# A change to a kernel

A Trainium2 kernel in raw Bass. Each change is traced through the code before it is run; then its result is given, and at the end why.

## The kernel

This version passes the check below. Parts that the changes do not touch are left out, as marked.

~~~python
from contextlib import ExitStack
import concourse.bass as bass
import concourse.mybir as mybir
from concourse.alu_op_type import AluOpType as ALU
F32 = mybir.dt.float32
F32R = mybir.dt.float32r
F16 = mybir.dt.float16
U32 = mybir.dt.uint32
I32 = mybir.dt.int32
ACT = mybir.ActivationFunctionType
AX_X = mybir.AxisListType.X
P = 128
# ... lines 13 to 16 left out
def program(nc, x, ctx_1024, g_xattn, g_ffn, r0_w, sg0, su0, sd0, eg0, eu0, ed0,
            Wq, bq, Wk, bk, Wv, bv, Wo, bo, r1_w, wg1, wu1, wd1, swg1, swu1, swd1, out):
    B, S, H = x.shape
    KEYS = ctx_1024.shape[1]
    TOK = B * S
    TILES = TOK // P
    TPB = S // P
    assert H == P and S == 512 and B == 4
    CH, CW = 15, 35
    COLS = CH * CW
    PAD = COLS - S
    HALF = (KEYS + 1) // 2
    LOWER = KEYS - HALF
    FIRST_ROWS, DIST_ROWS = 24, 40
    KROWS = 64 + DIST_ROWS
    SLOTS = HALF + CH - 1
    MEET = HALF - 1
    FIRST_SLOT = [0, 64]
    LSLOT = 64 + SLOTS + 1
    MIRROR = 2 * 64 + LOWER - 1
    CTX_PARTS = [(0, slice(0, 32)), (64, slice(HALF, HALF + 32)), (32, slice(32, HALF)), (96, slice(HALF + 32, KEYS))]
    LANE = LSLOT * CW
    ON_LANE = SLOTS * CW
    assert 2 * HALF - KEYS in (0, 1) and HALF <= DIST_ROWS and 16 * B == 64
    def lanes(d, b):
        return slice(64 * d + 16 * b, 64 * d + 16 * b + CH)
# ... lines 43 to 45 left out
    E1, I1 = wg1.shape[0], wg1.shape[1]
    assert P == 2 * I0 and E0 == 64 and E1 <= 32
    EXPERTS = [E0, E1]
    CHUNKS = TOK // 512
    GROUPS = [1 + E0 // 2, -(-I1 * (E1 + 1) // P)]
    PEEL, BODY, REST = 3, 4, 2
    LOOPS = [(n - PEEL - REST) // BODY for n in GROUPS]
    SHARED = [1, I1 // P]
    assert SHARED[0] < PEEL and SHARED[1] < PEEL
    assert all(PEEL + BODY * t + REST == n for n, t in zip(GROUPS, LOOPS)) and PEEL % 2 == 1
    ROUTE1_TILES = [slice(0, TILES - TPB), slice(TILES - TPB, TILES), slice(0, TILES)]
    ROUTE1_BEFORE = {2: [(0, 0), (1, 0), (2, 1), (2, 2)], 3: [(2, 3)], 4: [(2, 4)], 5: [(2, 5)]}
    SPLIT_AT = 2
    PATH_AT, PREP = 22, 4
# ... lines 60 to 65 stand in the diff
    RCOLS = RHEADS * KEYS
    RCH = -(-RCOLS // P)
    PAIR = 2
    UNITS, UPB = TILES // PAIR, TPB // PAIR
    UTOK = PAIR * P
    assert RROWS == RHEADS * HD and RCOLS <= 512 and 2 * UTOK <= 512 and 2 * RHEADS <= RROWS
    CHUNK_ROWS = [min(P, RCOLS - P * c) for c in range(RCH)]
    CHUNK_HEADS = [(c, i) for c in range(RCH) for i in range(P * c // KEYS, (P * c + CHUNK_ROWS[c] - 1) // KEYS + 1)]
    def pieces(first, last):
        found = []
        while first < last:
            n = min(last, (first // I1 + 1) * I1) - first
            found.append((first // I1 - 1, first % I1, n))
# ... lines 79 to 81 left out
    with ctx:
# ... lines 83 to 88 left out
        ps = [bank_quad[:, r, :] for r in range(RG)]
        ps += [ctx.enter_context(nc.psum_tensor(f"bank{i}", [P, 512], F32)) for i in (4, 5)]
        ps += [bank_pair[:, r, :] for r in range(2)]
        scr_d = nc.dram_tensor("scr_d", (B, CH, LSLOT, CW), F32).ap()
        scr_one = nc.dram_tensor("scr_one", (TOK,), F32).ap()
        scr_w1 = nc.dram_tensor("scr_w1", (GROUPS[1], P, WIDE), F32).ap()
        scr_mask = [nc.dram_tensor("scr_mask0", (E0 // 2, B, 2, S), F32).ap(),
                    nc.dram_tensor("scr_mask1", (E1, TOK), F32).ap()]
        scr_on = nc.dram_tensor("scr_on", (2, B, CH + 1, SLOTS, CW), F32).ap()
# ... lines 98 to 116 left out
        iota_e = sb("iota_e", [P, E1])
# ... lines 118 to 120 left out
        TABLE = 2 + 2 * CH
        CORNER, BASE, UP_VALID, LEFT_VALID = 0, 1, 2, 2 + CH
# ... lines 123 to 127 left out
        meet_pick = sb("meet_pick", [P, 2, CH, B])
# ... lines 129 to 133 left out
        w_hi = sb("w_hi", [P, 2, WIDE], F32R)
        w_lo = sb("w_lo", [P, 2, WIDE], F32R)
        prep_in = sb("prep_in", [P, PREP, WIDE])
        prep_out = sb("prep_out", [P, 2, WIDE])
        router = [sb("router0", [P, E0]), sb("router1", [P, E1])]
        act_hi = sb("act_hi", [P, 2, 512], F32R)
        act_lo = sb("act_lo", [P, 2, 512], F32R)
# ... lines 141 to 156 left out
        router1_rows = sb("router1_rows", [E1, P])
# ... lines 158 to 170 left out
        def view(shape, dt=F32):
# ... lines 172 to 177 left out
            assert mark[0] <= ARENA
# ... lines 179 to 191 left out
        dl = view([SLOTS, CW])
        rst = view([SLOTS + 1, CW + 1])
        MST = 16
        assert SLOTS - MST <= MEET
        mst = view([MST, CW])
        lg = view([SLOTS + 1, 2, CW], F16)
        mark[0] = 0
        pmask = view([B, COLS + PAD])
        qex = view([SLOTS + 1, CW + 1])
        pair = view([SLOTS + 1, CW], F16)
        thr = view([SLOTS + 1, CW], F16)
        ent = view([SLOTS + 1, CW], F16)
        on = view([SLOTS, CW])
        PIECE, AHEAD = 4, 16
        PIECES = [(SLOTS - PIECE * (g + 1), SLOTS - PIECE * g) for g in range(SLOTS // PIECE - 1)]
        PIECES.append((0, PIECES[-1][0]))
        ON_PARTS = [(25, SLOTS), (13, 25), (0, 13)]
        ON_PIECES = [1 + [p[0] for p in PIECES].index(first) for first, last in ON_PARTS]
        mark[0] = 0
        mask = view([2, TOK])
        act_s = view([2, 512])
        act_a = view([2, 512])
        yT = view([CHUNKS, 512])
# ... lines 215 to 223 left out
        hit = [view([TILES, E1]) for c in range(2)]
# ... lines 225 to 277 left out
        FF = [dict((n, sem(f"ff{f}_{n}")) for n in (
            "whi", "wlo", "gate", "up", "silu", "t", "act", "ahi", "alo", "down", "yT", "back")) for f in range(2)]
# ... lines 280 to 287 left out
        def products(f, u):
            return u - CHUNKS * SHARED[f]
# ... lines 290 to 299 left out
        s_zero = sem("scratch_zeroed")
# ... lines 301 to 320 left out
        s_blank = sem("lanes_blank")
# ... lines 322 to 334 left out
        s_path = [sem(f"path_rows{d}") for d in range(2)]
        s_xa = sem("aligned_sum")
        s_upd = sem("x_updated")
        s_out = sem("out_stored")
        x_t = x.rearrange("b (q p) h -> b p q h", p=P)
        out_t = out.rearrange("b (q p) h -> b p q h", p=P)
        def at(t, offset, ap):
            return bass.AP(tensor=t.tensor, offset=t.offset + offset, ap=ap)
        def sl(b):
            return slice(S * b, S * (b + 1))
        def wait_low(engine, k, b):
            pool_before = POOL_LOW * min(max(k - 1, 0), 2)
            if k in (1, 2) and b < POOL_LOW:
# ... lines 348 to 353 stand in the diff
            return ps[(b, b % 2, b % 2, max(b - 1, 0))[k]]
        def score_bank(j):
            return bank_quad[:, 2 * (j % 3) - 2:2 * (j % 3)] if j < 7 and j % 3 else bank_pair
        def dist_bank(b):
            return ps[B + b]
        def logit_bank(f, b):
            E = EXPERTS[f]
            bank, col = (2 + b % 2, 0) if f == 0 else (3, b * TPB * E)
            return ps[bank][:, col:col + TPB * E].rearrange("p (t e) -> p t e", e=E)
        def prep_rows(first, last):
            found = []
            for m, (shared, experts) in enumerate(((swg1, wg1), (swu1, wu1))):
                if first < I1:
                    n = min(last, I1) - first
                    found.append((slice(0, n), m, shared[first:first + n, :]))
                if last > I1:
                    n = max(first, I1)
                    found.append((slice(n - first, last - first), m, experts.rearrange("e i h -> (e i) h")[n - I1:last - I1, :]))
            return found
        def store_dist(engine, d, b, first, last, stored):
            rows = slice(64 * d + first, 64 * d + last)
            engine.dma_start(at(scr_d[b], rows.start * CW, [[CW, last - first], [LANE + CW, CH], [1, CW]]),
                             d2[rows, b, :].rearrange("i (c w) -> i c w", w=CW)).then_inc(stored, 16)
        def load_lanes(engine, d, b, first, last, loaded):
            engine.dma_start(dl[lanes(d, b), first:last].rearrange("c s w -> c (s w)"),
                             scr_d[b, :, FIRST_SLOT[d] + first:FIRST_SLOT[d] + last].rearrange("c s w -> c (s w)")).then_inc(loaded, 16)
# ... lines 380 to 384 left out
        def later_lanes(engine, d):
# ... lines 386 to 388 left out
            for b in range(B):
                load_lanes(engine, d, b, FIRST_ROWS, SLOTS, s_dld2)
        def lanes_laid(engine):
            engine.wait_ge(s_dld, 16 * 2 * B)
        def store_path(engine, part, d):
# ... lines 394 to 397 left out
            if d == 1:
                first, last = SLOTS - last, SLOTS - first
            engine.dma_start(scr_on[d, :, :, first:last, :].rearrange("b c s w -> (b c) (s w)"),
                             on[64 * d:64 * (d + 1), first:last].rearrange("c s w -> c (s w)")).then_inc(s_onst[d], 16)
        def load_path(engine, part, d):
# ... lines 403 to 405 left out
            at_cell = first * CW if d == 0 else (SLOTS - last) * CW - (CH - 1) * lane
            for b in range(B):
                cells = pmask[row:row + last - first, b, PAD * (1 - d):PAD * (1 - d) + COLS].rearrange("i (c w) -> i c w", w=CW)
                engine.dma_start(cells, at(scr_on[d, b], at_cell, [[CW, last - first], [lane, CH], [1, CW]])).then_inc(s_path[d], 16)
        def cells(engine, g, done):
            s0, s1 = PIECES[g]
            for d in range(2):
                half = slice(64 * d, 64 * (d + 1))
                out_half = on[half, s0:s1, :] if d == 0 else on[half, SLOTS - s1:SLOTS - s0, :][:, ::-1, ::-1]
                engine.tensor_tensor(out_half, ent[half, s0:s1, :], qex[half, s0:s1, 1:CW + 1], ALU.subtract).then_inc(done, 1)
        def load_prep(engine, g, r0, r1):
            j = g % PREP
            if g >= PREP:
                engine.wait_ge(s_pt, g - PREP + 1)
# ... lines 420 to 427 stand in the diff
                at_row += n
        def prep_span(g):
            return P * g, min(P * (g + 1), I1 * (E1 + 1))
        block = ctx.enter_context(nc.Block())
        POOL_CONST = 27
        @block.sync
        def _(sp):
            for b in range(B):
                sp.dma_start(x_res[:, TPB * b:TPB * (b + 1), :], x_t[b]).then_inc(s_x[b], 16)
            sp.dma_start(gates[:, 0:2], g_xattn.partition_broadcast(P)).then_inc(s_gate, 16)
            sp.dma_start(gates[:, 2:4], g_ffn.partition_broadcast(P)).then_inc(s_gate, 16)
            sp.dma_start(router[0][:], r0_w).then_inc(s_rw[0], 16)
            for m, w in enumerate((Wq, Wk, Wv, Wo)):
                sp.dma_start(w4[:, m, :], w).then_inc(s_aw, 16)
            for m, v in enumerate((bq, bk)):
                sp.dma_start(bias2[:, m:m + 1], v.rearrange("(p o) -> p o", o=1)).then_inc(s_aw, 16)
            sp.dma_start(bv_row[:], bv.rearrange("(o p) -> o p", o=1)).then_inc(s_aw, 16)
            sp.dma_start(bo_all[:], bo.partition_broadcast(P)).then_inc(s_aw, 16)
# ... lines 446 to 451 stand in the diff
                sp.dma_start(w_raw[k * I0 // 2:(k + 1) * I0 // 2, 0, DOWN:DOWN + P],
                             sd0[k * I0 // 2:(k + 1) * I0 // 2]).then_inc(FF_RAW[0][0], 16)
            def raw0(g, j):
                r = bass.ds(g - 1, 1)
                dst = w_raw[:, j, 0:DOWN].rearrange("p (m k i) -> p m k i", m=2, k=2)
                for m, w in enumerate((eg0, eu0)):
                    src = w.rearrange("(k r) h i -> r h k i", k=2)[r].rearrange("a h k i -> (a h) k i")
                    sp.dma_start(dst[:, m], src).then_inc(FF_RAW[0][j], 16)
                for k in range(2):
                    src = ed0[32 * k:32 * (k + 1)][r].rearrange("a i h -> (a i) h")
                    sp.dma_start(w_raw[I0 * k:I0 * (k + 1), j, DOWN:DOWN + P], src).then_inc(FF_RAW[0][j], 16)
# ... lines 463 to 473 stand in the diff
                for d in range(2):
                    store_dist(sp, d, b, 0, FIRST_ROWS, s_dst[b])
                if b >= 1:
                    sp.wait_ge(s_dst[b - 1], 32)
                    for d in range(2):
                        load_lanes(sp, d, b - 1, 0, FIRST_ROWS, s_dld)
            sp.wait_ge(s_dst[B - 1], 32)
            for d in range(2):
                load_lanes(sp, d, B - 1, 0, FIRST_ROWS, s_dld)
            later_rows(sp, 0)
            later_lanes(sp, 0)
            for g in range(PREP, GROUPS[1]):
# ... lines 486 to 494 left out
            def mask0(g, j, chunks, loaded):
                for k in range(2):
                    row = scr_mask[0][bass.ds(g - 1, 1), chunks, k, :].rearrange("a b s -> (a b) s")
                    dst = mask[I0 * k:I0 * (k + 1), j, S * chunks.start:S * chunks.stop].rearrange("p (b s) -> p b s", s=S)
# ... lines 499 to 501 left out
            def mask1(g, j, shared=(True, False)):
                parts = pieces(P * g, min(P * (g + 1), I1 * (E1 + 1)))
# ... lines 504 to 506 left out
                at_row = 0
                for e, i, n in parts:
                    if (e < 0) in shared:
                        row = scr_one if e < 0 else scr_mask[1][e]
                        sp.dma_start(mask[at_row:at_row + n, j, :], row.partition_broadcast(n)).then_inc(FF_MASK[1][j], 16)
                    at_row += n
# ... lines 513 to 517 left out
            def store_masks1():
                sp.wait_ge(s_wt, B + 1)
                for q in range(P // 32):
                    dst = at(scr_mask[1], 32 * q, [[TOK, E1], [P, TILES], [1, 32]])
                    sp.dma_start(dst, wT[1][32 * q:32 * q + E1]).then_inc(s_mst[B], 16)
            sp.wait_ge(s_upd, B)
            store_masks0(0)
            for b in range(B):
# ... lines 526 to 528 left out
                mask0(1, 1, slice(b, b + 1), s_mask1[b])
            mask0(2, 0, slice(0, B), FF_MASK[0][0])
            with sp.Fori(0, (GROUPS[0] - PEEL) // 2) as t:
                for jj in range(2):
# ... lines 533 to 535 left out
                    sp.wait_ge(FF[0]["act"], CHUNKS * (g - 1))
                    mask0(g, j, slice(0, B), FF_MASK[0][j])
            for j in range(2):
                sp.wait_ge(s_pst[j], 16 * ((GROUPS[1] + 1 - j) // 2))
            sp.wait_ge(FF[0]["wlo"], GROUPS[0])
# ... lines 541 to 550 left out
            for g in range(3, GROUPS[1]):
# ... lines 552 to 554 left out
                if g >= 4:
                    sp.wait_ge(FF[1]["act"], CHUNKS * (g - 1))
# ... lines 557 to 562 left out
        def _(pool):
# ... lines 564 to 568 left out
            nc.gpsimd.iota(iota_e[:], pattern=[[1, E1]], base=0, channel_multiplier=0,
# ... lines 570 to 591 left out
            nc.gpsimd.affine_select(out=meet_pick[:], in_=minus_ones[:, 0:2 * CH * B].rearrange("p (d c b) -> p d c b", d=2, c=CH),
                                    compare_op=ALU.is_equal, fill=0.0, base=0,
                                    pattern=[[-64, 2], [-1, CH], [-16, B]], channel_multiplier=1).then_inc(s_pool, 1)
# ... lines 595 to 601 left out
            def lane_constants(rows, first, left_from):
                nc.gpsimd.affine_select(out=by_lane[rows, CORNER:CORNER + 1], in_=rst[rows, 0, 0:1], compare_op=ALU.is_ge, fill=0.0,
                                        base=-first - 1, pattern=[[0, 1]], channel_multiplier=1).then_inc(s_pool, 1)
                nc.gpsimd.iota(by_lane[rows, BASE:BASE + 1], pattern=[[0, 1]], base=-CW * first - (S - 1 if first else 0),
                               channel_multiplier=CW, allow_small_or_imprecise_dtypes=True).then_inc(s_pool, 1)
                for col, base in ((UP_VALID, first), (LEFT_VALID, left_from)):
                    nc.gpsimd.affine_select(out=by_lane[rows, col:col + CH], in_=ones[rows, 0:CH], compare_op=ALU.is_ge, fill=1e6,
                                            base=-base, pattern=[[-1, CH]], channel_multiplier=1).then_inc(s_pool, 1)
            lane_constants(slice(0, 32), 16, 17)
            pool.wait_ge(s_pool, 22)
            lane_constants(slice(0, 16), 0, 0)
# ... lines 613 to 617 left out
            def normalise(k, b):
                pool.wait_ge(s_rstd, B * k + b + 1)
                for t in range(TPB * b + ND, TPB * (b + 1)):
                    nc.gpsimd.tensor_scalar(xn[:, t, :], x_res[:, t, :], mv[:, t, 0:1], rstd[:, 3, t:t + 1],
                                            ALU.subtract, ALU.mult).then_inc(s_xnp, 1)
# ... lines 623 to 640 left out
            def attention():
                pool.wait_ge(s_aw, 16 * 8)
                pool.wait_ge(s_tg, 1)
                nc.gpsimd.tensor_scalar(bo_all[:], bo_all[:], tgate[:, 1:2], None, ALU.mult).then_inc(s_gbo, 1)
# ... lines 645 to 649 left out
            def route0(b):
                tiles = slice(TPB * b, TPB * (b + 1))
                pool.wait_ge(s_rcp, b + 1)
                nc.gpsimd.tensor_tensor(rest[0][:, tiles, :], aff[0][:, tiles, :], rest[0][:, tiles, :],
                                        ALU.subtract).then_inc(s_dif, 1)
                pool.wait_ge(s_dif, b + 1)
                for k in range(2):
                    ins = nc.gpsimd.tensor_tensor(wsel[0][:, b, TPB * k:TPB * (k + 1), :], rest[0][:, tiles, 32 * k:32 * (k + 1)],
                                                  rsum[:, 2, tiles].unsqueeze(2).broadcast_to([P, TPB, 32]), ALU.mult)
                ins.then_inc(s_sel, 1)
            def feed_forward(f):
                def unit(g, k):
                    u = CHUNKS * g + k
# ... lines 663 to 669 stand in the diff
                        for b in range(B):
                            route0(b)
                    unit(u // CHUNKS, u % CHUNKS)
                with pool.Fori(0, LOOPS[f]) as t:
                    for u in range(BODY * CHUNKS):
                        unit(BODY * t + PEEL + u // CHUNKS, u % CHUNKS)
                for u in range(CHUNKS * (GROUPS[f] - REST), CHUNKS * GROUPS[f]):
                    unit(u // CHUNKS, u % CHUNKS)
            norm(1)
            feed_forward(0)
            norm(2)
            attention()
# ... lines 682 to 684 left out
        def _(act):
            def context():
                act.wait_ge(s_ct, 1)
                turned = ps[6].rearrange("p (b r) -> p b r", b=B)
                nc.scalar.activation(ctxT_neg[:, :, 0:64], turned[:, :, 0:64], ACT.Copy, scale=-2.0)
                nc.scalar.activation(ctxT_neg[:, :, 64:KROWS], turned[:, :, MIRROR - KROWS + 1:MIRROR - 64 + 1][:, :, ::-1],
                                     ACT.Copy, scale=-2.0).then_inc(s_ctn, 1)
                for first, rows in ((0, slice(0, HALF)), (HALF, slice(64, 64 + LOWER))):
                    n = rows.stop - rows.start
                    nc.scalar.activation(ctxT[:, :, first:first + n], turned[:, :, rows], ACT.Copy).then_inc(s_ctn, 1)
            def lane_tables():
                act.wait_ge(s_lt, 1)
                nc.scalar.activation(lane_table[:], ps[7][:, 0:TABLE + B], ACT.Copy).then_inc(s_lc, 1)
                nc.scalar.activation(rst[:, 0, 0:1], ps[7][:, CORNER:CORNER + 1], ACT.Copy).then_inc(s_lane, 1)
            def root(k, b):
                act.wait_ge(s_bn, B * k + b + 1)
                tiles = slice(TPB * b, TPB * (b + 1))
                nc.scalar.activation(std[:, tiles], veps[:, tiles], ACT.Sqrt).then_inc(s_std, 1)
            def high(k, b):
                act.wait_ge(s_xt, B * k + b + 1)
                bank = turn_bank(k, b)
                if k == 0:
                    nc.scalar.activation(xT0[:, b, :], bank[:], ACT.Copy).then_inc(s_xhi, 1)
# ... lines 708 to 710 left out
                else:
                    if k >= 1:
                        nc.scalar.activation(xT[:, sl(b)], bank[:], ACT.Copy).then_inc(s_xT, 1)
                    nc.scalar.activation(xn_hi[:, sl(b)], bank[:], ACT.Copy).then_inc(s_xhi, 1)
# ... lines 715 to 752 left out
            nc.scalar.activation(dl, ones[:, 0:CW].unsqueeze(1).broadcast_to([P, SLOTS, CW]), ACT.Copy, scale=0.0).then_inc(s_blank, 1)
# ... lines 754 to 759 left out
            nc.scalar.activation(wq_hi[:], w4[:, 0, :], ACT.Copy)
# ... lines 761 to 763 left out
            nc.scalar.activation(ctxT4[:], ctxT[:].unsqueeze(2).broadcast_to([P, B, RHEADS, KEYS]), ACT.Copy).then_inc(s_c4, 1)
            later_rows(act, 1)
            act.wait_ge(s_khi, 1)
            def split_first(f):
                for g in range(2):
                    act.wait_ge(FF_RAW[f][g], 16 * RAW_DMAS[f])
                    nc.scalar.activation(w_hi[:, g, :], w_raw[:, g, :], ACT.Copy).then_inc(FF[f]["whi"], 1)
            def attention_zeros():
                def zeros(tile, n):
                    flat = tile.rearrange("p (n c) -> p n c", c=P)
                    nc.scalar.activation(flat, ones[:].unsqueeze(1).broadcast_to([P, n, P]), ACT.Copy, scale=0.0).then_inc(s_az, 1)
# ... lines 775 to 777 left out
            def value_block(c, i):
                rows = slice(0, CHUNK_ROWS[c])
# ... lines 780 to 782 left out
                nc.scalar.activation(vbd[rows, :, c, :, HD * i:HD * (i + 1)],
                                     ps[1 + c][rows].rearrange("p (b r i d) -> p b r i d", b=B, r=RG, i=RHEADS)[:, :, :, i, :],
                                     ACT.Copy, scale=key_head[rows, c, HD * i:HD * i + 1]).then_inc(s_vb, 1)
            split_first(0)
            for g in range(GROUPS[1]):
# ... lines 788 to 790 left out
                nc.scalar.activation(prep_out[:, g % 2, :], ps[7][:, 0:WIDE], ACT.Copy).then_inc(s_pout, 1)
                if g == GROUPS[1] - 1 - PREP:
                    nc.scalar.activation(prep_in[:, g % PREP].rearrange("p (n c) -> p n c", c=P),
                                         ones[:].unsqueeze(1).broadcast_to([P, 3, P]), ACT.Copy, scale=0.0).then_inc(s_pzero, 1)
# ... lines 795 to 800 left out
                if 2 <= g < 2 + RHEADS:
# ... lines 802 to 805 left out
                    for k_all, k_head in ((kT_hi, kbd_hi), (kT_lo, kbd_lo)):
                        ins = nc.scalar.activation(k_head[:, :, h, :], k_all[:].bitcast(F32).rearrange("p (b k) -> p b k", b=B),
                                                   ACT.Copy, scale=rowmask[:, h:h + 1])
                    ins.then_inc(s_kbd, 1)
                    nc.scalar.activation(head_minus[:, h, :], ones[:, 0:KEYS], ACT.Copy,
# ... lines 811 to 814 left out
                    store_path(act, 0, 1)
                    load_path(act, 0, 1)
            act.wait_ge(s_rt, 1)
            nc.scalar.activation(router[1][:], ps[6][:, 0:E1], ACT.Copy).then_inc(s_r1, 1)
            for part in range(1, len(ON_PARTS)):
                store_path(act, part, 1)
                load_path(act, part, 1)
            def scores0(b):
                act.wait_ge(s_logit, b + 1)
                nc.scalar.activation(aff[0][:, TPB * b:TPB * (b + 1), :], logit_bank(0, b), ACT.Sigmoid).then_inc(s_score, 1)
            def exp1(part):
                act.wait_ge(s_rsub, part + 1)
                nc.scalar.activation(rest[1][:, ROUTE1_TILES[part], :], rest[1][:, ROUTE1_TILES[part], :], ACT.Exp).then_inc(s_rexp, 1)
# ... lines 828 to 838 stand in the diff
                        act.wait_ge(FF[f]["down"], CHUNKS * g)
                        act.wait_ge(FF_RAW[f][1 - j], load)
                        nc.scalar.activation(w_hi[:, 1 - j, :], w_raw[:, 1 - j, :], ACT.Copy).then_inc(FF[f]["whi"], 1)
                    act.wait_ge(FF[f]["gate"], u + 1)
                    if isinstance(g, int) and 2 <= u < CHUNKS * SHARED[f] + 2:
# ... lines 844 to 850 stand in the diff
                    for k in range(CHUNKS):
                        if f == 1 and g == 0 and k == 2:
                            high(3, B - 1)
                            exp1(0)
                            exp1(1)
                        unit(g, k, g % 2, raw_loaded(f, g + 1) if g >= 1 else None)
                with act.Fori(0, LOOPS[f]) as t:
                    for i in range(BODY):
                        for k in range(CHUNKS):
                            unit(BODY * t + PEEL + i, k, (PEEL + i) % 2, raw_loaded(f, PEEL + i + 1) + raw_loaded(f, 0) * (BODY // 2) * t)
                for g in range(GROUPS[f] - REST, GROUPS[f]):
                    for k in range(CHUNKS):
                        unit(g, k, g % 2, raw_loaded(f, g + 1) if g + 1 < GROUPS[f] else None)
                hi(units - 1, 1)
                for n in range(CHUNKS):
                    act.wait_ge(FF[f]["down"], units - CHUNKS + n + 1)
                    nc.scalar.activation(yT[:, n, :], ps[n][:], ACT.Copy).then_inc(FF[f]["yT"], 1)
            def attention():
                def exp(u, c):
                    n = RCH * u + c
                    rows = slice(0, CHUNK_ROWS[c])
# ... lines 872 to 874 left out
                    nc.scalar.activation(expT[rows, c], bank_quad[rows, :, 0:UTOK], ACT.Exp, scale=float(HD) ** -0.5).then_inc(s_exp, 1)
                def copy_sums(u):
# ... lines 877 to 879 left out
                    nc.scalar.activation(av_sums[:, u % 2].rearrange("p d t -> p (d t)"), ps[4][:], ACT.Copy).then_inc(s_nd, 1)
                def copy_most(u):
# ... lines 882 to 884 left out
                    nc.scalar.activation(mostT[:, u % 2, :], ps[5][:, UTOK:2 * UTOK], ACT.Copy).then_inc(s_mc, 1)
# ... lines 886 to 910 left out
        def _(pe):
# ... lines 912 to 957 left out
            def project_values(c, b):
                pe.wait_ge(s_c4, 1)
                pe.wait_ge(s_sq, B)
                rows = CHUNK_ROWS[c]
                out_b = ps[1 + c][0:rows, P * b:P * (b + 1)]
                keys = ctxT4[:, b].rearrange("p i k -> p (i k)")[:, P * c:P * c + rows]
                nc.tensor.matmul(out_b, keys, w4[:, 2, :], start=True, stop=False)
                nc.tensor.matmul(out_b, ones[0:1, 0:rows], bv_row[:], start=False, stop=True).then_inc(s_vp, 1)
            def meet(c):
# ... lines 967 to 971 left out
                nc.tensor.matmul(sums[:, S - first - n:S - first], meet_pick[:, 1, c, :], mst[:, (MEET + c) % MST, 0:n][:, ::-1],
                                 start=False, stop=c == CH - 1, skip_group_check=True).then_inc(s_meet, 1)
            loads = [0] * PREP
            for g in range(GROUPS[1]):
                j = g % PREP
                r0, r1 = prep_span(g)
                loads[j] += 16 * (len(prep_rows(r0, r1)) + len(pieces(r0, r1)))
# ... lines 979 to 994 left out
            nc.tensor.transpose(ps[6][:, 0:E1], router1_rows[:], ident[0:E1, 0:E1]).then_inc(s_rt, 1)
# ... lines 996 to 1000 left out
            rows = slice(0, 64 + LOWER)
            for b in range(B):
                for q in range(TPB):
                    mm = nc.tensor.matmul(ps[4 + b][:, P * q:P * (q + 1)], pmask[rows, b, PAD + P * q:PAD + P * (q + 1)],
                                          ctx_sb[rows, b, :], start=True, stop=True)
# ... lines 1006 to 1010 left out
            def query(n):
# ... lines 1012 to 1015 left out
                tok = slice(512 * n, 512 * (n + 1))
                three_pass(query_bank(n)[:], wq_hi[:], wq_lo[:], xn_hi[:, tok], xn_lo[:, tok]).then_inc(s_qp, 1)
            def logits(f, b):
# ... lines 1019 to 1021 left out
                for q in range(TPB):
                    tok = slice(S * b + P * q, S * b + P * (q + 1))
# ... lines 1024 to 1033 left out
            def attention():
                pe.wait_ge(s_kbd, RHEADS)
                pe.wait_ge(s_hm, RHEADS)
                def group(r):
                    return slice(RROWS * r, RROWS * (r + 1))
                def scores(j):
                    i, half = j // 2, j % 2
                    b, tok = i // TPB, slice(P * i, P * (i + 1))
# ... lines 1042 to 1044 left out
                    for n, (q_all, k_all) in enumerate(((xn_hi, kbd_hi), (xn_lo, kbd_hi), (xn_hi, kbd_lo))):
                        for r in range(2):
                            rows = group(2 * half + r)
                            mm = nc.tensor.matmul(score_bank(j)[:, r, 0:RCOLS], q_all[rows, tok],
                                                  k_all[rows, b].rearrange("p h k -> p (h k)"), start=n == 0, stop=n == 2)
# ... lines 1050 to 1056 left out
                def scores_by_key(u, c):
                    n, rows_out = RCH * u + c, CHUNK_ROWS[c]
                    b, tok = u // UPB, slice(UTOK * u, UTOK * (u + 1))
# ... lines 1060 to 1065 left out
                    for m, (k_all, q_all) in enumerate(((kbd_hi, xn_hi), (kbd_hi, xn_lo), (kbd_lo, xn_hi), (head_minus, mostT))):
                        if m == RG - 1 and c == 0:
                            pe.wait_ge(s_mc, u + 1)
                        for r in range(RG):
                            rows = group(r)
                            keys = k_all[rows] if k_all is head_minus else k_all[rows, b]
                            right = mostT[rows, u % 2] if q_all is mostT else q_all[rows, tok]
# ... lines 1073 to 1114 left out
                    ahead(4 * u + 10)
                values(UNITS - 1, 2)
                project(UNITS - 2)
                pe.wait_ge(s_r1, 1)
                logits(1, 0)
                turn(3, B - 2)
                logits(1, 1)
            def feed_forward(f):
                units = CHUNKS * GROUPS[f]
                def gate_up(g, k, j):
                    u = CHUNKS * g + k
                    if k == 0:
                        pe.wait_ge(FF[f]["wlo"], g + 1)
# ... lines 1128 to 1135 stand in the diff
                               xn_hi[:, tok], xn_lo[:, tok]).then_inc(FF[f]["up"], 1)
# ... lines 1137 to 1147 stand in the diff
                    turn(1, 0)
                    turn(1, 1)
                    logits(0, 0)
                    turn(1, 2)
                    logits(0, 1)
                    turn(1, 3)
                    logits(0, 2)
                    logits(0, B - 1)
                for k in range(2):
                    wait_low(pe, 2 * f + 1, k)
                    if f == 1 and k == 0:
                        pe.wait_ge(s_nd, UNITS)
# ... lines 1160 to 1170 left out
                for u in range(2, CHUNKS * PEEL):
                    if u < CHUNKS:
# ... lines 1173 to 1177 left out
                    gate_up(u // CHUNKS, u % CHUNKS, u // CHUNKS % 2)
                    down(u - 2, (u - 2) % CHUNKS, (u - 2) // CHUNKS % 2)
                with pe.Fori(0, LOOPS[f]) as t:
                    for i in range(BODY):
                        g, j = BODY * t + PEEL + i, (PEEL + i) % 2
                        for k in range(CHUNKS):
                            gate_up(g, k, j)
                            down(CHUNKS * g + k - 2, (k + 2) % CHUNKS, j if k >= 2 else 1 - j)
                for u in range(CHUNKS * (GROUPS[f] - REST), units):
                    gate_up(u // CHUNKS, u % CHUNKS, u // CHUNKS % 2)
                    down(u - 2, (u - 2) % CHUNKS, (u - 2) // CHUNKS % 2)
                def back(n):
                    if n == 0:
                        pe.wait_ge(FF[f]["silu"], units)
# ... lines 1192 to 1200 left out
                for n in range(1, CHUNKS):
# ... lines 1202 to 1207 left out
        def _(dve):
# ... lines 1209 to 1217 left out
            def rsqrt(b, part):
                tiles = slice(TPB * b, TPB * (b + 1))
                if part == 0:
# ... lines 1221 to 1226 left out
                    done(nc.vector.tensor_scalar(rstd[:, 0, tiles].bitcast(I32), veps[:, tiles].bitcast(I32), -0.5, ROOT_OVER,
                                                 ALU.mult, ALU.add))
                else:
                    settle()
                    done(nc.vector.tensor_tensor(rstd[:, 1, tiles], rstd[:, 0, tiles], rstd[:, 0, tiles], ALU.mult))
                    settle()
                    done(nc.vector.scalar_tensor_tensor(rstd[:, 2, tiles], rstd[:, 1, tiles], -0.5, veps[:, tiles],
                                                        ALU.mult, ALU.mult))
                    settle()
                    last = nc.vector.scalar_tensor_tensor(rstd[:, 3 if part == 3 else 0, tiles], rstd[:, 2, tiles], 1.5,
                                                          rstd[:, 0, tiles], ALU.add, ALU.mult)
# ... lines 1238 to 1241 left out
            def normalise(k, b):
                dve.wait_ge(s_rstd, B * k + b + 1)
                for t in range(TPB * b, TPB * b + ND):
                    nc.vector.tensor_scalar(xn[:, t, :], x_res[:, t, :], mv[:, t, 0:1], rstd[:, 3, t:t + 1],
                                            ALU.subtract, ALU.mult).then_inc(s_xn, 1)
# ... lines 1247 to 1250 left out
            def update(n, col):
                xb = x_res[:, TPB * n:TPB * (n + 1), :].rearrange("p q h -> p (q h)")
                nc.vector.scalar_tensor_tensor(xb, ps[4 + n][:], tgate[:, col:col + 1], xb, ALU.mult, ALU.add).then_inc(s_upd, 1)
            def query(n):
                dve.wait_ge(s_qhi, n + 1)
                tok = slice(512 * n, 512 * (n + 1))
                nc.vector.scalar_tensor_tensor(xn_lo[:, tok], query_bank(n)[:], bias2[:, 0:1], xn_hi[:, tok].bitcast(F32),
                                               ALU.add, ALU.subtract).then_inc(s_qlo, 1)
            def norm(k, ready):
                for b in range(B + 1):
                    p = b - 1
                    new, old = slice(TPB * b, TPB * (b + 1)), slice(TPB * p, TPB * (p + 1))
                    if b < B:
                        ready(b)
                    if p >= 0:
                        dve.wait_ge(s_std, B * k + p + 1)
                        r0 = done(nc.vector.reciprocal(rstd[:, 0, old], std[:, old]))
# ... lines 1268 to 1272 left out
                    if p >= 0:
                        after(r0)
                        r1 = done(nc.vector.tensor_tensor(rstd[:, 1, old], rstd[:, 0, old], rstd[:, 0, old], ALU.mult))
# ... lines 1276 to 1278 left out
                    if p >= 0:
                        after(r1)
                        r2 = done(nc.vector.scalar_tensor_tensor(rstd[:, 2, old], rstd[:, 1, old], -0.5, veps[:, old],
                                                                 ALU.mult, ALU.mult))
# ... lines 1283 to 1286 left out
                    if p >= 0:
                        after(r2)
                        nc.vector.scalar_tensor_tensor(rstd[:, 3, old], rstd[:, 2, old], 1.5, rstd[:, 0, old],
                                                       ALU.add, ALU.mult).then_inc(s_rstd, 1)
# ... lines 1291 to 1306 left out
            def context():
                dve.wait_ge(s_ctx, 16 * len(CTX_PARTS))
                sq_step = done(nc.vector.tensor_tensor(aasq[:], ctx_sb[:], ctx_sb[:], ALU.mult))
# ... lines 1310 to 1316 left out
            def corrected(b):
                dve.wait_ge(s_root, b + 1)
                rows = slice(0, KROWS)
                inv = done(nc.vector.tensor_scalar(dinv[rows, b, :].bitcast(I32), droot[rows, b, :].bitcast(I32), -1, HALF_OVER,
                                                   ALU.mult, ALU.add))
                inv = done(nc.vector.tensor_tensor(d2[rows, b, 0:S], d2[rows, b, 0:S], droot2[rows, b, :], ALU.subtract))
                after(inv)
                done(nc.vector.tensor_tensor(d2[rows, b, 0:S], d2[rows, b, 0:S], dinv[rows, b, :], ALU.mult))
                settle()
                nc.vector.tensor_tensor(d2[rows, b, 0:S], d2[rows, b, 0:S], droot[rows, b, :], ALU.add).then_inc(s_dist, 1)
# ... lines 1327 to 1331 left out
            minus = done(nc.vector.scalar_tensor_tensor(minus_sum[:], units[:, :, 0, :], -1.0, units[:, :, 1, :],
                                                        ALU.mult, ALU.subtract))
            after(minus)
            nc.vector.tensor_reduce(minus_row[:], minus_sum[:].rearrange("p r h -> p h r"), AX_X, ALU.add).then_inc(s_rm, 1)
            def first_lo(f):
                for g in range(2):
                    dve.wait_ge(FF[f]["whi"], g + 1)
                    nc.vector.tensor_tensor(w_lo[:, g, :], w_raw[:, g, :], w_hi[:, g, :].bitcast(F32),
                                            ALU.subtract).then_inc(FF[f]["wlo"], 1)
            shift = [15] + list(range(CH)) + [31] + list(range(16, 16 + CH))
# ... lines 1342 to 1344 left out
            def left_steps(s):
# ... lines 1346 to 1348 left out
                else:
                    nc.vector.scalar_tensor_tensor(lg[:, s, 0, :], left, valid(LEFT_VALID, s), least, ALU.mult,
                                                   ALU.is_lt).then_inc(s_steps, 1)
            dve.wait_ge(s_lane, 1)
            for s in range(SLOTS):
# ... lines 1354 to 1366 left out
                else:
                    nc.vector.scalar_tensor_tensor(lg[:, s, 1, :], prev[:, 0:CW], valid(UP_VALID, s), prev[:, 1:CW + 1],
                                                   ALU.mult, ALU.is_le)
                dve.wait_ge(s_upper, s + 1)
                nc.vector.tensor_tensor_scan(cur[:, 1:CW + 1], mst[:, s % MST, :], dl[:, s, :], cur[:, 0:1],
# ... lines 1372 to 1374 left out
                if s == CH:
                    done(nc.vector.memset(lg[:, SLOTS, :, :], 0.0))
            dve.wait_ge(s_scan, SLOTS)
            left_steps(SLOTS - 1)
            def thresholds(s0, s1):
                nc.vector.scalar_tensor_tensor(thr[:, s0:s1, :], lg[:, s0:s1, 0, :], 2.0, lg[:, s0 + 1:s1 + 1, 1, :],
                                               ALU.mult, ALU.max)
# ... lines 1382 to 1384 left out
            def meeting():
                dve.wait_ge(s_meet, CH)
# ... lines 1387 to 1391 left out
                dve.wait_ge(s_steps, SLOTS)
                thresholds(SLOTS - AHEAD, SLOTS)
                dve.wait_ge(s_pool, POOL_CONST)
                dve.wait_ge(s_mrep, 1)
                done(nc.vector.tensor_scalar(qex[:, SLOTS, :], lane_columns[:], ps[0][:, 0:1], None, ALU.is_le))
# ... lines 1397 to 1399 left out
            for k in range(SLOTS):
                slot = SLOTS - 1 - k
# ... lines 1402 to 1413 left out
            dve.wait_ge(s_exit, SLOTS)
            for g in range((SLOTS - 2) // PIECE, len(PIECES)):
# ... lines 1416 to 1427 left out
            def route0(b):
                tiles = slice(TPB * b, TPB * (b + 1))
# ... lines 1430 to 1444 left out
            def route1(part, step):
                E = E1
# ... lines 1447 to 1458 left out
                if step == 1:
# ... lines 1460 to 1464 left out
                    done(nc.vector.tensor_tensor(sc, ex, by_tile(2), ALU.mult))
# ... lines 1466 to 1479 left out
                if step == 4:
# ... lines 1481 to 1484 left out
                    done(nc.vector.tensor_tensor(ex, sc, by_tile(2), ALU.mult))
# ... lines 1486 to 1488 left out
                    done(nc.vector.tensor_tensor(wsel[1][:, tiles, 0:E], ex, hits[0], ALU.mult))
# ... lines 1490 to 1493 left out
            def attention():
# ... lines 1495 to 1501 left out
                def split_most(u):
# ... lines 1503 to 1508 left out
                    rows = most_split[:, u % 2].rearrange("p t (r a h) -> p t r a h", r=RG, h=RHEADS)
                    nc.vector.tensor_copy(rows[:, :, :, 0, :], all_heads).then_inc(s_mhi, 1)
                    dve.wait_ge(s_mhi, u + 1)
                    nc.vector.tensor_tensor(rows[:, :, :, 1, :], all_heads, rows[:, :, :, 0, :].bitcast(F32),
                                            ALU.subtract).then_inc(s_msp, 1)
                def invert(u, half):
                    cols = slice(P * half, P * (half + 1))
# ... lines 1516 to 1519 left out
                def normalise_heads(u):
# ... lines 1521 to 1523 left out
                    nc.vector.tensor_tensor(avT[:, u % 2, :], av_sums[:, u % 2, 0], rden[:], ALU.mult).then_inc(s_nrm, 1)
                def add_unit(u):
# ... lines 1526 to 1530 left out
                    nc.vector.scalar_tensor_tensor(xu, ps[5][:, 0:UTOK], tgate[:, 1:2], xu, ALU.mult, ALU.add).then_inc(s_au, 1)
# ... lines 1532 to 1588 left out
                add_unit(UNITS - 1)
                unit_stats(UNITS - 1)
                for part in range(4):
                    rsqrt(B - 1, part)
                normalise(3, B - 1)
            def feed_forward(f):
                def split_lo(g, j):
                    dve.wait_ge(FF[f]["whi"], g + 1)
                    nc.vector.tensor_tensor(w_lo[:, j, :], w_raw[:, j, :], w_hi[:, j, :].bitcast(F32),
                                            ALU.subtract).then_inc(FF[f]["wlo"], 1)
                def unit(g, k, j, half, last=False):
                    u = CHUNKS * g + k
                    i = k % 2
# ... lines 1602 to 1615 stand in the diff
                        dve.wait_ge(FF_MASK[f][j], mask_loaded(half))
# ... lines 1617 to 1623 stand in the diff
                        u = CHUNKS * g + k
                        if f == 0 and u == 0:
                            route0(0)
                            for b in range(1, B):
                                route0(b)
                                turn0(b - 1)
                        if f == 0 and u == 1:
                            turn0(B - 1)
                        if f == 1 and u == 2:
                            low(3, B - 1)
                        if f == 1 and u in ROUTE1_BEFORE:
                            for part, step in ROUTE1_BEFORE[u]:
                                route1(part, step)
                        unit(g, k, g % 2, g // 2)
                with dve.Fori(0, LOOPS[f]) as t:
                    for i in range(BODY):
                        for k in range(CHUNKS):
                            unit(BODY * t + PEEL + i, k, (PEEL + i) % 2, BODY // 2 * t + (PEEL + i) // 2)
                for g in range(GROUPS[f] - REST, GROUPS[f]):
                    for k in range(CHUNKS):
                        unit(g, k, g % 2, g // 2, last=g == GROUPS[f] - 1)
# ... lines 1645 to 1649 left out
            for n in range(CHUNKS):
# ... lines 1651 to 1672 left out
~~~

## The check

Each version is built for the chip and then run in the instruction-level simulator with its race detector on. The run must end, and the outputs must be finite and agree with the reference within bounds. A version can fail by a data race, a semaphore race, a deadlock, NaN or inf, wrong values, a read of memory that it has not written, or a refusal by the build. The simulator fills memory that was never written with NaN and refuses most reads of bytes that still belong to an earlier tile.

## Change 1, to the kernel above

~~~diff
--- before.py
+++ after.py
@@ -60,6 +60,8 @@
     MEET_PARTS, VALUE_AT = {7: range(0, 4), 8: range(4, 8), 9: range(8, 12), 10: range(12, CH)}, 16
     TURN3 = {5: 0, 7: 1}
     UP, DOWN, WIDE = P, 2 * P, 3 * P
+    LAST = slice(32, 64)
+    assert 0 < I1 * (E1 + 1) - P * (GROUPS[1] - 1) <= LAST.start
     HEADS, HD = 16, H // 16
     RG = 4
     RROWS, RHEADS = P // RG, HEADS // RG
@@ -348,6 +350,8 @@
                 engine.wait_ge(s_xlp, pool_before + b + 1)
             else:
                 engine.wait_ge(s_xlo, B * (k - 1) + b + 1 - pool_before - (POOL_LOW if k in (1, 2) else 0))
+        def hidden_rows(f, u):
+            return LAST if f == 1 and isinstance(u, int) and u >= CHUNKS * (GROUPS[1] - 1) else slice(0, P)
         def query_bank(n):
             return ps[4 + n % 2]
         def turn_bank(k, b):
@@ -420,8 +424,10 @@
             if r1 - r0 < P:
                 engine.wait_ge(s_pzero, 1)
             for rows, m, src in prep_rows(r0, r1):
+                if r1 - r0 < P:
+                    rows, m = slice(LAST.start * m + rows.start, LAST.start * m + rows.stop), 0
                 engine.dma_start(prep_in[rows, j, P * m:P * (m + 1)], src).then_inc(s_pin[j], 16)
-            at_row = 0
+            at_row = LAST.start if r1 - r0 < P else 0
             for e, i, n in pieces(r0, r1):
                 wd = swd1 if e < 0 else wd1[e]
                 engine.dma_start(prep_in[:, j, DOWN + at_row:DOWN + at_row + n], wd[:, i:i + n]).then_inc(s_pin[j], 16)
@@ -446,6 +452,11 @@
             sp.dma_start(router1_rows[:], r1_w).then_inc(s_rw[1], 16)
             sp.wait_ge(s_pool, 2)
             sp.dma_start(scr_one.rearrange("(p c) -> p c", c=P), ones[0:TOK // P, :]).then_inc(s_one, 16)
+            sp.wait_ge(s_blank, 1)
+            for first in range(0, LSLOT, SLOTS):
+                n = min(SLOTS, LSLOT - first)
+                sp.dma_start(scr_d[:, :, first:first + n].rearrange("b c s w -> (b c) (s w)"),
+                             dl[0:B * CH, 0:n].rearrange("p s w -> p (s w)")).then_inc(s_zero, 16)
             sp.dma_start(w_raw[:, 0, 0:I0], sg0).then_inc(FF_RAW[0][0], 16)
             sp.dma_start(w_raw[:, 0, UP:UP + I0], su0).then_inc(FF_RAW[0][0], 16)
             for k in range(2):
@@ -463,11 +474,6 @@
             raw0(1, 1)
             for g in range(PREP):
                 load_prep(sp, g, *prep_span(g))
-            sp.wait_ge(s_blank, 1)
-            for first in range(0, LSLOT, SLOTS):
-                n = min(SLOTS, LSLOT - first)
-                sp.dma_start(scr_d[:, :, first:first + n].rearrange("b c s w -> (b c) (s w)"),
-                             dl[0:B * CH, 0:n].rearrange("p s w -> p (s w)")).then_inc(s_zero, 16)
             sp.wait_ge(s_zero, 16 * -(-LSLOT // SLOTS))
             for b in range(B):
                 sp.wait_ge(s_dist, b + 1)
@@ -663,7 +669,10 @@
                     pool.wait_ge(FF[f]["ahi"], u + 1)
                     if not (isinstance(g, int) and u < 2):
                         pool.wait_ge(FF[f]["down"], u - 1)
-                    nc.gpsimd.tensor_tensor(act_lo[:, k % 2, :], act_a[:, k % 2, :], act_hi[:, k % 2, :].bitcast(F32),
+                    rows = hidden_rows(f, u)
+                    if rows == LAST:
+                        pool.wait_ge(FF[f]["alo"], u)
+                    nc.gpsimd.tensor_tensor(act_lo[rows, k % 2, :], act_a[rows, k % 2, :], act_hi[rows, k % 2, :].bitcast(F32),
                                             ALU.subtract).then_inc(FF[f]["alo"], 1)
                 for u in range(CHUNKS * PEEL):
                     if f == 0 and u == 0:
@@ -828,11 +837,12 @@
             def feed_forward(f):
                 units = CHUNKS * GROUPS[f]
                 def hi(u, j):
+                    rows = hidden_rows(f, u)
                     act.wait_ge(FF[f]["act"], u + 1)
                     if not (isinstance(u, int) and u < 2):
                         act.wait_ge(FF[f]["alo"], u - 1)
                         act.wait_ge(FF[f]["down"], u - 1)
-                    nc.scalar.activation(act_hi[:, j, :], act_a[:, j, :], ACT.Copy).then_inc(FF[f]["ahi"], 1)
+                    nc.scalar.activation(act_hi[rows, j, :], act_a[rows, j, :], ACT.Copy).then_inc(FF[f]["ahi"], 1)
                 def unit(g, k, j, load=None):
                     u = CHUNKS * g + k
                     if k == SPLIT_AT and load is not None:
@@ -844,7 +854,8 @@
                         act.wait_ge(FF[f]["act"], u - 1)
                     elif not (isinstance(g, int) and u < 2):
                         act.wait_ge(FF[f]["t"], products(f, u - 1))
-                    nc.scalar.activation(act_s[:, k % 2, :], ps[4 + k % 2][:], ACT.Silu).then_inc(FF[f]["silu"], 1)
+                    rows = hidden_rows(f, u)
+                    nc.scalar.activation(act_s[rows, k % 2, :], ps[4 + k % 2][0:rows.stop - rows.start], ACT.Silu).then_inc(FF[f]["silu"], 1)
                     if not (isinstance(g, int) and u < 1):
                         hi(u - 1, (k + 1) % 2)
                 for g in range(PEEL):
@@ -1128,8 +1139,12 @@
                     if not (isinstance(g, int) and u < 2):
                         pe.wait_ge(FF[f]["silu"], u - 1)
                     tok = slice(512 * k, 512 * (k + 1))
+                    if hidden_rows(f, u) == LAST:
+                        pe.wait_ge(FF[f]["act"], u - 1)
                     three_pass(ps[4 + k % 2][:], w_hi[:, j, 0:P], w_lo[:, j, 0:P],
                                xn_hi[:, tok], xn_lo[:, tok]).then_inc(FF[f]["gate"], 1)
+                    if hidden_rows(f, u) == LAST:
+                        return
                     if not (isinstance(g, int) and u < 2):
                         pe.wait_ge(FF[f]["act"], u - 1)
                     three_pass(ps[6 + k % 2][:], w_hi[:, j, UP:UP + P], w_lo[:, j, UP:UP + P],
@@ -1137,11 +1152,12 @@
                 def down(u, n, j):
                     i = n % 2
                     first, last = isinstance(u, int) and u < CHUNKS, isinstance(u, int) and u >= units - CHUNKS
+                    rows = hidden_rows(f, u)
                     pe.wait_ge(FF[f]["ahi"], u + 1)
-                    nc.tensor.matmul(ps[n][:], w_hi[:, j, DOWN:DOWN + P], act_hi[:, i, :], start=first, stop=False)
-                    nc.tensor.matmul(ps[n][:], w_lo[:, j, DOWN:DOWN + P], act_hi[:, i, :], start=False, stop=False)
+                    nc.tensor.matmul(ps[n][:], w_hi[rows, j, DOWN:DOWN + P], act_hi[rows, i, :], start=first, stop=False)
+                    nc.tensor.matmul(ps[n][:], w_lo[rows, j, DOWN:DOWN + P], act_hi[rows, i, :], start=False, stop=False)
                     pe.wait_ge(FF[f]["alo"], u + 1)
-                    nc.tensor.matmul(ps[n][:], w_hi[:, j, DOWN:DOWN + P], act_lo[:, i, :],
+                    nc.tensor.matmul(ps[n][:], w_hi[rows, j, DOWN:DOWN + P], act_lo[rows, i, :],
                                      start=False, stop=last).then_inc(FF[f]["down"], 1)
                 if f == 0:
                     pe.wait_ge(s_rw[0], 16)
@@ -1602,14 +1618,19 @@
                     early = isinstance(g, int) and u < 2
                     if k == SPLIT_AT and not last and not (isinstance(g, int) and g == 0):
                         split_lo(g + 1, 1 - j)
+                    rows = hidden_rows(f, u)
                     dve.wait_ge(FF[f]["silu"], u + 1)
-                    dve.wait_ge(FF[f]["up"], u + 1)
+                    if rows == LAST:
+                        up = ps[4 + i][rows]
+                    else:
+                        dve.wait_ge(FF[f]["up"], u + 1)
+                        up = ps[6 + i][rows]
                     if isinstance(g, int) and g < SHARED[f]:
                         if not early:
                             dve.wait_ge(FF[f]["alo"], u - 1)
                         nc.vector.tensor_tensor(act_a[:, i, :], act_s[:, i, :], ps[6 + i][:], ALU.mult).then_inc(FF[f]["act"], 1)
                         return
-                    nc.vector.tensor_tensor(ps[6 + i][:], act_s[:, i, :], ps[6 + i][:], ALU.mult).then_inc(FF[f]["t"], 1)
+                    nc.vector.tensor_tensor(up, act_s[rows, i, :], up, ALU.mult).then_inc(FF[f]["t"], 1)
                     if f == 0 and isinstance(g, int) and g == 1:
                         dve.wait_ge(s_mask1[k], 16 * MASK_DMAS)
                     elif k == 0:
@@ -1617,7 +1638,7 @@
                     dve.wait_ge(FF[f]["t"], products(f, u + 1))
                     if not early:
                         dve.wait_ge(FF[f]["alo"], u - 1)
-                    nc.vector.tensor_tensor(act_a[:, i, :], ps[6 + i][:], mask[:, j, 512 * k:512 * (k + 1)],
+                    nc.vector.tensor_tensor(act_a[rows, i, :], up, mask[rows, j, 512 * k:512 * (k + 1)],
                                             ALU.mult).then_inc(FF[f]["act"], 1)
                 for g in range(PEEL):
                     for k in range(CHUNKS):
~~~

### Trace

1. The hunks, in order.
- Constants: `LAST = slice(32, 64)` and an assert on the size of the last ragged group.
- `hidden_rows(f, u)`: rows 32:64 for f = 1 in the last group, otherwise 0:128.
- `load_prep`: for a short group, gate weights go to partitions 0.. and up weights to partitions 32.., both in column block 0; down columns start at DOWN+32.
- SP: the zeroing of `scr_d` from `dl` (`s_blank`, `s_zero`) moves ahead of the `w_raw` and prep loads.
- Pool: `act_lo` narrowed to `rows`, with an extra wait on `alo`.
- ACT: `act_hi` narrowed; Silu reads `ps[4+k%2][0:32]` and writes `act_s[32:64]`.
- PE gate: an extra wait on `act`, then an early return without the up product.
- PE down: K rows 32:64.
- DVE: `up` becomes `ps[4+i][32:64]`, with no wait on `up`; product and mask use rows 32:64.

2. The assert and `hidden_rows`. `GROUPS[1]` is a ceiling, so the remainder n = I1(E1+1) − 128(G−1) is positive. Whether n ≤ 32 depends on shapes from the inputs, which are not printed. For example I1 = 288, E1 = 8 gives 2592 = 20·128 + 32, and G = 21 = 3 + 4·4 + 2 fits the older assert. This stays a small residual risk. Inside a `Fori`, u is not an int, so rows are 0:128; the last group is emitted statically because REST = 2.

3. Prep layout. For the last group `prep_rows` gives `slice(0, n)` for m = 0 and 1. The remap yields partitions 0:n and 32:32+n in columns 0:128. Transposed, columns 0:n of the gate block are gate weights and 32:32+n are up weights. Is the remaining area clean? `engine.wait_ge(s_pzero, 1)` precedes the loads, and ACT zeroes all of `prep_in[:, g % PREP]` at g = G−1−PREP, the same slot. The down piece lands in columns DOWN+32.., so after transposition its rows are 32:32+n. DMA counts are unchanged: two row loads and the same pieces, agreeing with PE's `len(prep_rows) + len(pieces)`. The transposes themselves are in left-out lines 979 to 994; ACT copies the full `ps[7][:, 0:WIDE]`.

4. The moved zeroing. Does SP now wait for something that needs its own later loads? `s_blank` is incremented by ACT on `nc.scalar.activation(dl, ... scale=0.0)`, before the printed `split_first(0)` and the prep loop, the ACT consumers of `w_raw` and prep data. The x, router and attention weights are issued before the moved wait. Lines 715 to 752 of ACT are left out, but no printed earlier step there needs `FF_RAW` or `s_pin`. `sp.wait_ge(s_zero, 16 * ...)` still stands before the first `store_dist`, so the order zero-then-store survives.

5. The gate bank in the last group. Let u0 = 4(G−1). PE at u0 waits silu ≥ u0−1 and act ≥ u0−1, then writes all of `ps[4]`, whose unit u0−2 used it only for Silu. At u0+2 the bank is reused: act ≥ u0+1 means unit u0's in-place product and mask read are complete. At u0+1 and u0+3 the same holds for `ps[5]`. The added wait therefore covers DVE's new use of the bank.

Can it block? PE asks for act of unit u−2 before issuing down(u−2). That act needs silu(u−2), the mask, and alo of unit u−4, whose down was issued long before. The replaced up product asked for the same count. No cycle.

6. Silu. ACT waits gate ≥ u+1 and the t count for unit u−2, so `act_s` is free. Input partitions start at 0 and output at 32. The Trainium skill states no rule against this for ScalarE; the quadrants are aligned and the shapes are both [32, 512]. DVE waits silu ≥ u+1 before touching `ps[4+i]`, so ACT and DVE never share the bank at once, and gate completion follows through ACT.

7. DVE operands. `nc.vector.tensor_tensor(up, act_s[rows...], up, ALU.mult)` has one PSUM and one SBUF input, satisfying the skill's PSUM limit of one tensor input from PSUM. The second instruction waits on t first. Output is fp32. `up` is no longer incremented in the last four units, and the printed DVE wait on it is skipped there.

8. The mask. `mask1` still sets `at_row = 0`, while DVE reads `mask[32:64, j]`. Are these the wrong expert's weights? If the last group's load covers only rows 0:n, rows 32:64 of slot j keep what group G−3 put there, since G−3 and G−1 share parity. Those hidden indices begin at 128(G−3)+32; the last expert begins at 128(G−1)+n−I1. They belong to it if I1 ≥ 224+n, which n ≤ 32 bounds by 256.

What is I1? The mask loop starts at g = 3 and waits act only for `g >= 4`, so slot 1 is first used at g = 3 and slot 0 at g = 2. `ROUTE1_BEFORE` also runs routing up to u = 5, so a masked unit 4 would be awaiting masks ahead of the final routing step. Hence SHARED[1] is 2, and I1 ≥ 256. Rows 32:64 of group G−3 therefore carry expert E1−1's row for all tokens, precisely the row needed. They were fully written and awaited two groups earlier. Columns with zero weights, if n < 32, contribute zero. The suspicion of wrong values closes, subject to left-out lines 504 to 506.

9. `act_a`, `act_hi`, `act_lo`. `act_a` waits alo ≥ u−1; ACT waits act ≥ u+1, alo and down; Pool waits ahi ≥ u+1, down, and all its previous instructions through alo ≥ u. All use rows 32:64, and every row read by the next step is written by the previous one. Pool touches SBUF only.

10. Down. Stationary `w_hi[32:64, j, DOWN:...]` and moving `act_hi[32:64]` both start at partition 32, one 32-row group. The output is still 128 partitions of `ps[n]`, start False, accumulating on bits set since the first group. The three matmuls share one row tile. The previous full-array write to `ps[n]` is four units earlier, with waits between, so the tiling guide's warning about different row tiles is not reached. Attention already uses 32-row groups of fp32r operands.

11. The tail. `back(0)` waits silu ≥ units, but `ps[4]` and `ps[5]` are now read by DVE after Silu. Does `back` overwrite them early? `update` reads `ps[4 + n]`, so back writes there. Back consumes yT, which ACT writes only after `hi(units - 1, 1)`, and that waits act ≥ units. So a wait on yT implies every DVE read is finished; the yT wait itself is in left-out lines 1192 to 1200, and the data need it.

12. Weighing. No certain fault emerges. The riskiest new access is `mask[rows, j, ...]` at rows 32:64; `for g in range(3, GROUPS[1])` with `if g >= 4` fix SHARED[1] at 2 and I1 at 256 or more. Next is DVE's reuse of the gate bank, closed by `pe.wait_ge(FF[f]["act"], u - 1)`. Residual doubt lies in the assert and in unprinted waits on `up`. The forecast is a pass.

Verdict before the run: it passes the check (chance of passing: 80 in 100).

### Result

The version passed the check. It also gave the right result on a Trainium2 chip.

## Why change 1 passed

A near version failed with a data race:

~~~text
RaceCondition: Serialization hazard (Pool instruction with Q7 core 2 reading SBUF partitions 32-47 then Pool instruction with Q7 core 0 reading SBUF partitions 32-47): the earlier instruction is Pool instruction #323 and engine Pool is only synchronized with Pool instructions through #322 when the current instruction issues; two Q7 cores both reading, or both writing, the same 16 SBUF partitions at the same time can corrupt data and hang the Pool engine (seen on trn2 hardware). Make the Pool engine wait for the earlier instruction's completion before it issues the current one.
Earlier instruction:
[cut]
~~~

From that version to this one:

~~~diff
--- before.py
+++ after.py
@@ -671,4 +671,6 @@
                         pool.wait_ge(FF[f]["down"], u - 1)
                     rows = hidden_rows(f, u)
+                    if rows == LAST:
+                        pool.wait_ge(FF[f]["alo"], u)
                     nc.gpsimd.tensor_tensor(act_lo[rows, k % 2, :], act_a[rows, k % 2, :], act_hi[rows, k % 2, :].bitcast(F32),
                                             ALU.subtract).then_inc(FF[f]["alo"], 1)
~~~

The easiest place to break is the Pool queue where the last group begins. `hidden_rows` changes the operands of `nc.gpsimd.tensor_tensor(act_lo[rows, ...])` from partitions 0:128 to 32:64. Q7 cores are counted from an operand's start partition (a settled fact here). In the unit before, partitions 32-47 therefore belong to core 2; in the first narrowed unit they belong to core 0. The GPSIMD page says consecutive Pool instructions are not a barrier between cores, so core 0 could start while core 2 still reads those partitions.

The near version lacks only `if rows == LAST:` and `pool.wait_ge(FF[f]["alo"], u)`. Its message names this hazard: core 2 reading 32-47, then core 0 reading 32-47, with Pool synchronized only through #322 when #323 must be complete. The pair is likely the last full-height unit and the first narrowed one. Since each unit increments `alo` once, a count of u means units 0 to u−1 have completed, the preceding one included. The rule that two cores must not read the same 16 partitions at once comes from the message. The waits on `ahi` and `down` do not cover the preceding `act_lo` instruction.

The trace in hindsight. The forecast was right, but the deciding hazard was never named. Step 9 lists the right wait, "all its previous instructions through alo ≥ u", yet treats it as a data-flow count and closes with "Pool touches SBUF only"; the change of Q7 core on partitions 32-47 is missing. Step 12 ranks the mask read and the gate bank as riskiest instead.

Step 2 rested on an unprinted I1; the passing build settles that the assert holds. Step 8 rested on left-out lines 504 to 506, step 11 on 1192 to 1200 and step 3 on 979 to 994. The passing run settles the doubts about mask values, the bank handover to `back` and waits on `up` for the simulator, and the chip run gave the right result.

To carry over. When a change moves the start partition of a Pool compute instruction, recompute which Q7 core serves each 16 partitions before and after, and check that Pool waits for the completion of the preceding Pool instruction wherever a different core takes over the same partitions.
